# A change to a kernel

A Trainium2 kernel in raw Bass. Each change is traced through the code before it is run; then its result is given, and at the end why.

## The inputs

From the reference program:

~~~python
kernel_name = 'mk_conv_preact_d2_conv_nchw512_e6a6fe'
~~~

The reference program's inputs, by name, type and shape:

~~~text
x: float32 [16, 512, 64, 64]
L0_conv_K_w: float32 [49, 512]
L0_conv_K_b: float32 [49]
L0_conv_conv0_w: float32 [512, 512]
L0_conv_conv0_b: float32 [512]
L0_conv_ln_w: float32 [512, 7, 7]
L0_conv_ln_b: float32 [512, 7, 7]
L0_conv_conv1_w: float32 [512, 512]
L0_conv_conv1_b: float32 [512]
L1_conv_WA: float32 [128, 512]
L1_conv_bA: float32 [128]
L1_conv_WB: float32 [128, 512]
L1_conv_bB: float32 [128]
L1_conv_WV: float32 [128, 512]
L1_conv_bV: float32 [128]
L1_conv_WR: float32 [512, 128]
L1_conv_bR: float32 [512]
~~~

## The kernel

This version passes the check below. Parts that the changes do not touch are left out, as marked.

~~~python
from contextlib import ExitStack
import concourse.bass as bass
from concourse import mybir
F32 = mybir.dt.float32
F16 = mybir.dt.float16
ALU = mybir.AluOpType
ACT = mybir.ActivationFunctionType
AX = mybir.AxisListType
P = 128
B, C, H, W = 16, 512, 64, 64
HW = H * W
CT = C // P
K = 7
KK = K * K
S = 4
PHASES = S * S
A = H // S
PIX = A * A
PHASED = PHASES * 2 * PIX
CHUNK = 512
CHUNKS = HW // CHUNK
GC = P // PHASES
PC = 2 * GC
PAIRS = C // PC
PPT = P // PC
BATCH = 4
NT = HW // P
R = 3
SROW = 16
RCOL = 3 * S
FPAD = 436
RROW = 2 * R * S * SROW
TOEP = 2 * R * R * P
BUILDS = R * S
ROW_BLOCKS = (1, 0, 2)
assert RROW + (S - 1) * (SROW + 1) <= FPAD
GROUP = C // 32
MID = C // 4
QKV = 3 * MID
EPS = 1e-5
K_SCALE = 256.0
W_SCALE = 32.0
X_RING, T_RING, Y_RING, B_RING = 4, 2, 2, 4
OUTS = CT * CHUNKS
O_RING, O_LEAD = 8, 4
POOL_VU = 6
FETCHES = (CT * PHASES - POOL_VU, CT * PHASES)
RAW_SLOTS = 6
NR = 4
LAG = 3
AHEAD = 2 * CT
class Chain:
    def __init__(self, eng, sem, per_image):
        self.eng, self.sem, self.per, self.n, self.i = eng, sem, per_image, 0, None
    def after(self, ins):
        self.n += 1
        ins.then_inc(self.sem, 1)
        self.eng.wait_ge(self.sem, self.n if self.i is None else self.base + self.i * self.per + self.n)
    def loop(self, i):
        if self.i is None:
            self.base = self.n
        self.n, self.i = 0, i
    def close(self):
        assert self.n == self.per, self.n
def conv_attention_program(nc, x, KwT, Kb, c0T, c0b, lnw, lnb, c1T, c1b, w1T, b1, WRT, bR, out):
    DVE_PER = 59
    with ExitStack() as ctx:
        def sb(name, shape, dt):
            return ctx.enter_context(nc.sbuf_tensor(name, shape, dt))
        def sem(name):
            return ctx.enter_context(nc.semaphore(name))
        X = sb("X", [P, CT, HW], F32)
        N = sb("N", [P, CT, PHASED], F16)
        YN = sb("YN", [P, HW], F32)
        CW = YN[:, :].rearrange("p (l t o) -> p l t o", l=2, t=CT)
        V = YN[:, :]
        XS = sb("XS", [P, 2 * X_RING * 2 * PIX], F16)
        XT = XS[:, 0:NR * 2 * C].rearrange("p (r n) -> p r n", r=NR)
        GT = XS[:, 0:2 * C].bitcast(F32)
        GD = XS[:, 2 * C:2 * C + 2 * MID].bitcast(F32)
        RAW = sb("RAW", [P, 2, 2 * BATCH, RROW], F16)
        TW = sb("TW", [P, T_RING, 2 * TOEP], F16)
        YS = sb("YS", [P, Y_RING, CHUNK], F32)
        raw = RAW[:, :, :, :].rearrange("p a b c -> p (a b c)")
        assert RAW_SLOTS * CHUNK * 2 <= 4 * BATCH * RROW
        STG = [raw[:, k * 2 * CHUNK:(k + 1) * 2 * CHUNK].bitcast(F32) for k in range(RAW_SLOTS)] + [
            XS[:, k * 2 * CHUNK:(k + 1) * 2 * CHUNK].bitcast(F32) for k in (2, 3)]
        FR = sb("FR", [P, CT, FPAD], F16)
        FRD = nc.dram_tensor("filters", [C, FPAD], F16)
        filters = FRD.ap().rearrange("(t p) n -> p t n", p=P)
        X1D = nc.dram_tensor("layer0", [C, HW], F32)
        layer0 = X1D.ap().rearrange("(t p) n -> p t n", p=P)
        arena = TW[:, :, :].rearrange("p a b -> p (a b)")
        LGf = arena[:, 0:2 * NT * KK].bitcast(F32)
        LG = LGf.rearrange("p (n k) -> p n k", k=KK)
        EX = arena[:, 2 * NT * KK:4 * NT * KK].rearrange("p (n h k) -> p n h k", h=2, k=KK)
        TB = arena[:, 0:NR * 2 * QKV].bitcast(F32).rearrange("p (r n) -> p r n", r=NR)
        AE = arena[:, NR * 2 * QKV:NR * 4 * QKV].bitcast(F32).rearrange("p (r n) -> p r n", r=NR)
        tail = max(4 * NT * KK, NR * 4 * QKV)
        assert tail + 4 * CHUNK <= T_RING * 2 * TOEP and Y_RING == 2 and NR == 4
        XN = [YS[:, 0, :], YS[:, 1, :],
# ... lines 102 to 104 left out
        WR = sb("WR", [P, C], F32)
        LW, LB = sb("LW", [P, CT, KK], F32), sb("LB", [P, CT, KK], F32)
        KB = sb("KB", [P, KK], F32)
        B1 = sb("B1", [P, QKV], F32)
        C0B, C1B, RB = sb("C0B", [P, CT], F32), sb("C1B", [P, CT], F32), sb("RB", [P, CT], F32)
        ID = sb("ID", [P, P], F32)
        IDh = sb("IDh", [P, P], F16)
        GM = sb("GM", [P, P], F32)
        ONE = sb("ONE", [P, P], F32)
        MK = sb("MK", [P, GC * S], F16)
        F0, F1 = sb("F0", [P, CT, KK], F32), sb("F1", [P, CT, KK], F32)
        ST = sb("ST", [P, CT, 8, 6], F32)
        MV = sb("MV", [P, CT, 2], F32)
        NS = sb("NS", [P, 6, CT], F32)
        NRM = sb("NRM", [P, 2, CT], F32)
        MX4 = sb("MX4", [P, 4, KK], F32)
        MX, MC, DG = sb("MX", [P, KK], F32), sb("MC", [P, 1], F32), sb("DG", [P, KK], F32)
        SE, RD = sb("SE", [P, KK], F32), sb("RD", [P, KK], F32)
        SC, RSC = sb("SC", [P, CT], F32), sb("RSC", [P, CT], F32)
        NM, SS, RR = (sb(n, [P, NR, 2], F32) for n in ("NM", "SS", "RR"))
        bank = [ctx.enter_context(nc.psum_tensor(f"bank{k}", [P, 512], F32)) for k in range(8)]
        half = [b[:, :].bitcast(F16) for b in bank]
        weights_in = sem("weights_in")
        turnstile = sem("turnstile")
# ... lines 129 to 135 left out
        rr_ready = sem("rr_ready")
        dve = sem("dve")
        stats = sem("stats")
        stats_pe = sem("stats_pe")
        stats_in = sem("stats_in")
        var_ready, root_ready = sem("var_ready"), sem("root_ready")
        norm_ready = sem("norm_ready")
        xn_ready, hi_ready, lo_ready = sem("xn_ready"), sem("hi_ready"), sem("lo_ready")
        lg_done, lg_read = sem("lg_done"), sem("lg_read")
        mx_part = sem("mx_part")
        mx_in, mx_pe = sem("mx_in"), sem("mx_pe")
        lg_shifted, e_ready, eh_ready, el_ready = (sem(n) for n in ("lg_shifted", "e_ready", "eh_ready", "el_ready"))
        t_done = sem("t_done")
        t_read = [sem("t_read_even"), sem("t_read_odd")]
        filters_done = sem("filters_done")
        f_in, f_pe = sem("f_in"), sem("f_pe")
        fr_ready = sem("fr_ready")
        fr_stored = sem("fr_stored")
        xs_in = [sem(f"xs_in{k}") for k in range(X_RING)]
        raw_in = [sem(f"raw_in{k}") for k in range(2)]
        raw_pool_in = sem("raw_pool_in")
        toep_ready = sem("toep_ready")
        conv_done = sem("conv_done")
        ys_ready = sem("ys_ready")
        y_in = [sem(f"y_in{k}") for k in range(Y_RING)]
        x1_added = sem("x1_added")
        ab_done, tb_ready, nm_ready, exp_done = (sem(n) for n in ("ab_done", "tb_ready", "nm_ready", "exp_done"))
        a_scaled, v_scaled = sem("a_scaled"), sem("v_scaled")
        gd_done, v_done, v_read = sem("gd_done"), sem("v_done"), sem("v_read")
        gt_in, gt_pe = sem("gt_in"), sem("gt_pe")
        o_done, o_added = sem("o_done"), sem("o_added")
        block = ctx.enter_context(nc.Block())
        def apart(eng):
            eng.sem_inc(turnstile, 1)
        def rows(t, k):
            half, u = divmod(k, S)
            return bass.AP(X, t * HW + (half * H // 2 + u) * W, [[CT * HW, P], [S * W, A // 2], [1, W]])
        def by_column(v):
            return v.rearrange("p (n v) -> p v n", v=S)
        def phased(t, k, lo):
            half, u = divmod(k, S)
            return bass.AP(N, t * PHASED + (u * 2 + lo) * PIX + half * P, [[CT * PHASED, P], [S * 2 * PIX, S], [1, P]])
        def pixels(t, nt, lo):
            half, u, v = nt // 16, nt // 4 % 4, nt % 4
            at = t * PHASED + ((v * S + u) * 2 + lo) * PIX + half * P
            return bass.AP(N, at, [[CT * PHASED, P], [1, P]])
        KTf = YN[:, 0:CT * KK].rearrange("p (t k) -> p t k", t=CT)
        W1f = YN[:, CT * KK:CT * (KK + QKV)].rearrange("p (t k) -> p t k", t=CT)
        def shifted(b, vu):
            v, u = divmod(vu, S)
            return (bass.AP(RAW, (vu * 2 + b % 2) * 2 * BATCH * RROW,
                            [[PHASES * 4 * BATCH * RROW, GC], [RROW, 2 * BATCH], [1, RROW]]),
                    bass.AP(FRD, b * BATCH * PC * FPAD + v * SROW + u, [[FPAD, GC], [GC * FPAD, 2 * BATCH], [1, RROW]]))
        @block.sync
        def _(sp):
            loads = [(KTf, KwT), (W1f, w1T), (WR[:, :], WRT), (LW[:, :, :], lnw), (LB[:, :, :], lnb),
                     (C0B[:, :], c0b), (C1B[:, :], c1b), (RB[:, :], bR),
                     (KB[:, :], Kb.partition_broadcast(P)), (B1[:, :], b1.partition_broadcast(P))]
            for dst, src in loads:
                sp.dma_start(dst, src).then_inc(weights_in, 16)
            def load(i, h):
                for t in range(CT):
                    src = x[bass.ds(i, 1), t * P:(t + 1) * P, h * (HW // 2):(h + 1) * (HW // 2)]
                    sp.dma_start(X[:, t, h * (HW // 2):(h + 1) * (HW // 2)],
                                 src.rearrange("o c n -> (o c) n")).then_inc(x_in[t][h], 16)
            def fetch(i, k):
                t, j = divmod(k, CHUNKS)
                sp.wait_ge(out_stored[k % O_RING], (i * (OUTS // O_RING) + k // O_RING + 1) * 16)
                sp.dma_start(STG[k % O_RING], layer0[:, t, j * CHUNK:(j + 1) * CHUNK]
                             ).then_inc(x1_in[k % O_RING], 16)
            def keep(i, t):
                sp.wait_ge(x1_added, (i * CT + t + 2) * 16)
                sp.dma_start(layer0[:, t, :], X[:, t, :]).then_inc(x1_stored, 16)
            for r in range(O_RING):
                sp.sem_inc(out_stored[r], 16)
            for h in range(2):
                load(0, h)
            sp.wait_ge(weights_split, 1)
            def image(i, more):
                sp.wait_ge(o_done, (i + 1) * OUTS)
                sp.dma_start(CW[:, 0, :, :], c0T).then_inc(cw_in, 16)
                sp.dma_start(CW[:, 1, :, :], c1T).then_inc(cw_in, 16)
                sp.wait_ge(filters_done, i * NT + NT)
                apart(sp)
                def fetch_filters(b):
                    if b == 0:
                        sp.wait_ge(fr_ready, i + 1)
                        sp.dma_start(filters, FR[:, :, :]).then_inc(fr_stored, 16)
                        sp.wait_ge(fr_stored, (i + 1) * 16)
                    if b >= 2:
                        sp.wait_ge(toep_ready, i * PAIRS * BUILDS + ((b - 1) * BATCH + T_RING) * BUILDS)
                    if b == 0:
                        for r in range(RAW_SLOTS):
                            sp.wait_ge(out_stored[r], (i * (OUTS // O_RING) + 1) * 16)
                            apart(sp)
                    apart(sp)
                    for vu in range(PHASES - POOL_VU if b == 0 else PHASES):
                        sp.dma_start(*shifted(b, vu)).then_inc(raw_in[b % 2], 16)
                for k in range(PAIRS):
                    t, q = divmod(k, PPT)
                    sp.wait_ge(conv_done, i * PAIRS + k + 1)
                    for h in range(2):
                        xo, first = (2 * (q % X_RING) + h) * 2 * PIX, q * PC + h * GC
                        sp.dma_start(XS[:, xo:xo + 2 * PIX], bass.AP(N, t * PHASED + first * CT * PHASED,
# ... lines 240 to 244 left out
                    if k % 4 == 1 and k > 4:
                        fetch_filters(k // 4 + 1) if k // 4 + 1 < 2 * CT else None
                    if k >= PPT and k % PPT == 7:
                        keep(i, k // PPT - 1)
                keep(i, CT - 1)
                sp.wait_ge(x1_stored, (i + 1) * CT * 16)
                apart(sp)
                for k in range(O_RING):
                    fetch(i, k)
# ... lines 254 to 264 left out
            with sp.Fori(0, B - 1) as i:
                image(i, True)
            image(B - 1, False)
            for r in range(O_RING):
                sp.wait_ge(out_stored[r], (B * (OUTS // O_RING) + 1) * 16)
        @block.gpsimd
        def _(pool):
            n = 0
            def put(ins):
                nonlocal n
                n += 1
                ins.then_inc(pool_const, 1)
                pool.wait_ge(pool_const, n)
            put(pool.memset(ID[:, :], 0.0))
            put(pool.affine_select(out=ID[:, :], in_=ID[:, :], compare_op=ALU.not_equal, fill=1.0, base=0,
                                   pattern=[[-1, P]], channel_multiplier=1))
            put(pool.tensor_copy(IDh[:, :], ID[:, :]))
            put(pool.memset(ONE[:, :], 1.0))
            for m, size, wide, value in ((GM, GROUP, GROUP, 1.0 / GROUP), (MK, PHASES, S, 1.0)):
                v = m[:, :].rearrange("p (a b) -> p a b", b=wide)
                put(pool.memset(m[:, :], value))
                put(pool.affine_select(out=v, in_=v, compare_op=ALU.is_ge, fill=0.0, base=0,
                                       pattern=[[-size, P // size], [0, wide]], channel_multiplier=1))
                put(pool.affine_select(out=v, in_=v, compare_op=ALU.is_ge, fill=0.0, base=size - 1,
                                       pattern=[[size, P // size], [0, wide]], channel_multiplier=-1))
            put(pool.memset(FR[:, :, :], 0.0))
            assert n == POOL_CONST
            def split(i, layer, k):
                ph, t = divmod(k, CT)
                pool.wait_ge(lo_ready, (i * 2 + layer) * 32 + k + 1)
                apart(pool)
                o = XN[k % NR].rearrange("p (a w) -> p a w", w=W)
                pool.tensor_scalar(o, rows(t, ph), NRM[:, 0, t:t + 1], NRM[:, 1, t:t + 1],
                                   ALU.mult, ALU.add).then_inc(xn_ready, 1)
            def scaled(i, nt):
                s = nt % NR
                pool.wait_ge(rr_ready, i * NT + nt + 1)
                apart(pool)
                pool.tensor_scalar(AE[:, s, 2 * MID:], AE[:, s, 2 * MID:], RR[:, s, 1:2], None, ALU.mult).then_inc(v_scaled, 1)
            def split_image(i):
                pool.wait_ge(norm_ready, i * 2 + 1)
                for k in range(OUTS):
                    split(i, 0, k)
            def image(i, more):
                pool.wait_ge(fr_stored, (i + 1) * 16)
                for r in range(RAW_SLOTS // 2):
                    apart(pool)
                    pool.wait_ge(out_stored[r], (i * (OUTS // O_RING) + 1) * 16)
                apart(pool)
                for vu in range(PHASES - POOL_VU, PHASES):
                    pool.dma_start(*shifted(0, vu)).then_inc(raw_pool_in, 16)
                pool.wait_ge(norm_ready, i * 2 + 2)
                for k in range(AHEAD + 2):
                    split(i, 1, k)
# ... lines 319 to 331 left out
        def _(act):
# ... lines 333 to 336 left out
            def root(k):
                act.wait_ge(var_ready, k)
                act.activation(NS[:, 3, :], NS[:, 2, :], ACT.Sqrt).then_inc(root_ready, 1)
            def split(i, layer, k):
                ph, t = divmod(k, CT)
                act.wait_ge(xn_ready, (i * 2 + layer) * 32 + k + 1)
                act.activation(phased(t, ph, 0), by_column(XN[k % NR]), ACT.Copy).then_inc(hi_ready, 1)
            def transposed(i, nt):
                act.wait_ge(t_done, i * NT + nt + 1)
                if nt >= NR:
                    act.wait_ge(filters_done, i * NT + nt - NR + 1)
                if nt == 2:
                    act.wait_ge(out_stored[6], (i * (OUTS // O_RING) + 1) * 16)
                act.activation(XT[:, nt % NR, :], half[T_BANK[nt % NR]], ACT.Copy).then_inc(t_read[0], 1)
            def split_image(i):
                root(i * 3 + 1)
                for k in range(OUTS):
                    split(i, 0, k)
            def image(i, more):
# ... lines 356 to 366 left out
                with act.Fori(0, CT) as t:
                    for q in range(PPT):
# ... lines 369 to 371 left out
                        act.wait_ge(y_in[s], (i * 16 + t * 4 + q // 2 + 1) * 32)
                        act.activation(YS[:, s, :], bank[q % B_RING][:, :], ACT.Copy).then_inc(ys_ready, 1)
                        act.wait_ge(ys_ready, c + 1 + B_RING)
                        if q == 0:
# ... lines 376 to 382 left out
                def a_scale(nt):
                    s = nt % NR
                    act.wait_ge(rr_ready, i * NT + nt + 1)
                    act.activation(AE[:, s, 0:MID], TB[:, s, 0:MID], ACT.Copy, scale=RR[:, s, 0:1]).then_inc(a_scaled, 1)
                def v_out(q):
                    act.wait_ge(v_done, i * NT + 4 * q + 4)
                    half_, u = divmod(q, S)
                    act.activation(bass.AP(YN, (half_ * H // 2 + u) * W, [[HW, P], [1, S], [S * W, A // 2], [S, A]]),
                                   bank[5 + q % 2][:, :].rearrange("p (v a b) -> p v a b", v=S, b=A),
                                   ACT.Copy).then_inc(v_read, 1)
                for nt in range(NT):
# ... lines 394 to 412 left out
            with act.Fori(0, B - 1) as i:
                image(i, True)
            image(B - 1, False)
        @block.vector
        def _(v):
            ch = Chain(v, dve, DVE_PER)
            v.sem_inc(lo_ready, NR)
            v.sem_inc(x1_added, 16)
            v.sem_inc(o_added, OUTS)
            v.sem_inc(toep_ready, BUILDS * T_RING)
            v.wait_ge(weights_in, 16 * 10)
            for f, h, l, s in ((KTf, KTh, KTl, K_SCALE), (W1f, W1h, W1l, W_SCALE)):
                ch.after(v.tensor_scalar(h[:, :, :], f, s, None, ALU.mult))
                last = v.scalar_tensor_tensor(out=l[:, :, :], in0=f, scalar=s, in1=h[:, :, :],
                                              op0=ALU.mult, op1=ALU.subtract)
                ch.after(last)
            v.sem_inc(weights_split, 1)
            def norm(i, k, n):
                v.sem_inc(stats_in, 1)
                v.wait_ge(stats_pe, i * 6 + 2 * k + 1)
                gm, df, va, ro, y0, tt = (NS[:, j, 0:n] for j in range(6))
                avg = 1.0 if n > 1 else 1.0 / P
                ch.after(v.tensor_scalar(gm, bank[7][:, 0:n], avg, None, ALU.mult))
                ch.after(v.tensor_tensor(df, MV[:, 0:n, 0], gm, ALU.subtract))
                ch.after(v.tensor_tensor(df, df, df, ALU.mult))
                ch.after(v.tensor_tensor(df, df, MV[:, 0:n, 1], ALU.add))
                v.sem_inc(stats_in, 1)
                v.wait_ge(stats_pe, i * 6 + 2 * k + 2)
                v.tensor_scalar(va, bank[7][:, 0:n], avg, EPS, ALU.mult, ALU.add).then_inc(var_ready, 1)
                v.wait_ge(root_ready, i * 3 + k + 1)
                ch.after(v.reciprocal(y0, ro))
                ch.after(v.tensor_tensor(tt, y0, y0, ALU.mult))
                ch.after(v.tensor_tensor(tt, tt, va, ALU.mult))
                ch.after(v.tensor_scalar(tt, tt, -0.5, 1.5, ALU.mult, ALU.add))
                ch.after(v.tensor_tensor(NRM[:, 0, 0:n], y0, tt, ALU.mult))
                ch.after(v.scalar_tensor_tensor(out=NRM[:, 1, 0:n], in0=gm, scalar=-1.0, in1=NRM[:, 0, 0:n],
                                                op0=ALU.mult, op1=ALU.mult))
            def split(i, layer, k):
                ph, t = divmod(k, CT)
                v.wait_ge(hi_ready, (i * 2 + layer) * 32 + k + 1)
                v.tensor_tensor(phased(t, ph, 1), by_column(XN[k % NR]), phased(t, ph, 0),
                                ALU.subtract).then_inc(lo_ready, 1)
            def logits(i, j):
                v.wait_ge(lg_done, i * 4 + j + 1)
                v.scalar_tensor_tensor(
                    out=LG[:, j * 8:(j + 1) * 8, :], in0=bank[j % 2][:, 0:8 * KK].rearrange("p (n k) -> p n k", k=KK),
                    scalar=1.0 / K_SCALE, in1=KB[:, :].unsqueeze(1).to_broadcast([P, 8, KK]),
                    op0=ALU.mult, op1=ALU.add).then_inc(lg_read, 1)
                v.wait_ge(lg_read, i * 4 + j + 1)
                v.tensor_reduce(MX4[:, j, :], LG[:, j * 8:(j + 1) * 8, :].rearrange("p n k -> p k n"), AX.X,
                                ALU.max).then_inc(mx_part, 1)
            def wide(ap2, n):
                return ap2.unsqueeze(2).to_broadcast([P, CT, n])
            def transposed(i, nt):
                v.wait_ge(t_done, i * NT + nt + 1)
                if nt >= NR:
                    v.wait_ge(filters_done, i * NT + nt - NR + 1)
                if nt == 3:
                    v.wait_ge(out_stored[7], (i * (OUTS // O_RING) + 1) * 16)
                v.tensor_copy(XT[:, nt % NR, :], half[T_BANK[nt % NR]]).then_inc(t_read[1], 1)
            def measure_x(i, t, k):
                if k % 4 == 0:
                    v.wait_ge(x_in[t][k // 4], (i + 1) * 16)
                v.bn_stats(ST[:, t, k, :], X[:, t, k * 512:(k + 1) * 512]).then_inc(stats, 1)
            def norm_image(i):
                v.wait_ge(stats, i * 64 + 32)
                for t in range(CT):
                    apart(v)
                    ch.after(v.bn_aggr(MV[:, t, :], ST[:, t, :, :]))
                norm(i, 0, CT)
                v.sem_inc(norm_ready, 1)
            def split_image(i, add_out):
                for ph in range(CHUNKS):
                    for t in range(CT):
                        add_out(ph * CT + t)
                        split(i, 0, ph * CT + t)
                    if ph % 2 == 0 and ph >= 2:
                        logits(i, ph // 2 - 1)
                logits(i, 3)
            def image(i, more):
                ch.loop(i)
                v.wait_ge(mx_part, i * 4 + 4)
                ch.after(v.tensor_reduce(MX[:, :], MX4[:, :, :].rearrange("p n k -> p k n"), AX.X, ALU.max))
                v.sem_inc(mx_in, 1)
                transposed(i, 1)
                v.wait_ge(mx_pe, i * 3 + 1)
                ch.after(v.tensor_reduce(MC[0:KK, :], bank[5][0:KK, 0:P], AX.X, ALU.max))
                ch.after(v.tensor_scalar(DG[0:KK, :], ID[0:KK, 0:KK], MC[0:KK, :], None, ALU.mult))
                v.sem_inc(mx_in, 1)
                v.wait_ge(mx_pe, i * 3 + 2)
                for j in range(5):
                    at = slice(j * 8, (j + 1) * 8)
                    if j < 4:
                        v.tensor_tensor(LG[:, at, :], LG[:, at, :], bank[5][:, 0:KK].unsqueeze(1).to_broadcast([P, 8, KK]),
                                        ALU.subtract).then_inc(lg_shifted, 1)
                    if j >= 1:
                        at = slice((j - 1) * 8, j * 8)
                        v.wait_ge(eh_ready, i * 4 + j)
                        v.tensor_tensor(EX[:, at, 1, :], LG[:, at, :], EX[:, at, 0, :], ALU.subtract).then_inc(el_ready, 1)
                    if j == 2:
                        transposed(i, 3)
                ch.after(v.tensor_reduce(SE[:, :], LG.rearrange("p n k -> p k n"), AX.X, ALU.add))
                v.sem_inc(mx_in, 1)
                for nt in range(5, NT, 2):
                    transposed(i, nt)
                v.wait_ge(mx_pe, i * 3 + 3)
                ch.after(v.reciprocal(RD[:, :], bank[5][:, 0:KK]))
                v.wait_ge(filters_done, (i + 1) * NT)
                acc = bank[4][:, 0:CT * KK].rearrange("p (t k) -> p t k", k=KK)
                ch.after(v.tensor_tensor(F0[:, :, :], acc, RD[:, :].unsqueeze(1).to_broadcast([P, CT, KK]), ALU.mult))
                v.sem_inc(f_in, 1)
                v.wait_ge(f_pe, i * 2 + 1)
                proj = bank[6][:, 0:CT * KK].rearrange("p (t k) -> p t k", k=KK)
                ch.after(v.tensor_tensor(F1[:, :, :], proj, wide(C0B[:, :], KK), ALU.add))
                ch.after(v.bn_stats(ST[:, 0, 0, :], F1[:, :, :].rearrange("p t k -> p (t k)")))
                apart(v)
                ch.after(v.bn_aggr(MV[:, 0, :], ST[:, 0, 0, :]))
                norm(i, 1, 1)
                ch.after(v.tensor_scalar(F1[:, :, :], F1[:, :, :], NRM[:, 0, 0:1], NRM[:, 1, 0:1], ALU.mult, ALU.add))
                ch.after(v.tensor_tensor(F1[:, :, :], F1[:, :, :], LW[:, :, :], ALU.mult))
                ch.after(v.tensor_tensor(F1[:, :, :], F1[:, :, :], LB[:, :, :], ALU.add))
                ch.after(v.tensor_scalar(F0[:, :, :], F1[:, :, :], 0.0, None, ALU.max))
                v.sem_inc(f_in, 1)
                v.wait_ge(f_pe, i * 2 + 2)
                ch.after(v.tensor_tensor(F1[:, :, :], proj, wide(C1B[:, :], KK), ALU.add))
                ch.after(v.tensor_reduce(SC[:, :], F1[:, :, :], AX.X, ALU.max, apply_absolute_value=True))
                ch.after(v.tensor_scalar(SC[:, :], SC[:, :], 1e-30, None, ALU.max))
                ch.after(v.reciprocal(RSC[:, :], SC[:, :]))
                ch.after(v.tensor_tensor(F1[:, :, :], F1[:, :, :], wide(RSC[:, :], KK), ALU.mult))
                cell = [bass.AP(FR, (h * RCOL + 4) * SROW + 4, [[CT * FPAD, P], [FPAD, CT], [SROW, K], [1, K]])
                        for h in range(2)]
                taps = F1[:, :, :].rearrange("p t (a b) -> p t b a", a=K)
                ch.after(v.tensor_copy(cell[0], taps))
                v.tensor_tensor(cell[1], taps, cell[0], ALU.subtract).then_inc(fr_ready, 1)
                def build(k):
                    b = k // BATCH
                    v.wait_ge(raw_in[b % 2], (i * FETCHES[b % 2] + (b // 2 + 1) * PHASES - (0 if b % 2 else POOL_VU)) * 16)
                    if b == 0:
                        v.wait_ge(raw_pool_in, (i + 1) * POOL_VU * 16)
                    v.wait_ge(conv_done, i * PAIRS + k - T_RING + 1 + X_RING)
                    for e in ROW_BLOCKS:
                        for j in range(S):
                            out_ = bass.AP(TW, (k % T_RING) * 2 * TOEP + e * 4 * R * P + j * S,
                                           [[T_RING * 2 * TOEP, P], [P, 4 * R], [PHASES, GC], [1, S]])
                            raw = bass.AP(RAW, (b % 2 * BATCH + k % BATCH) * 2 * RROW + j * SROW + e * S,
                                          [[4 * BATCH * RROW, P], [S * SROW, 4 * R], [0, GC], [1, S]])
                            mask = bass.AP(MK, 0, [[GC * S, P], [0, 4 * R], [S, GC], [1, S]])
                            v.tensor_tensor(out_, raw, mask, ALU.mult).then_inc(toep_ready, 1)
                def add(t, us):
                    for u in us:
                        for j in range(S):
                            xv = bass.AP(X, t * HW + (S - 1 - u) * W + S - 1 - j, [[CT * HW, P], [S * W, A], [S, A]])
                            yv = bass.AP(YN, (j * S + u) * PIX, [[HW, P], [A, A], [1, A]])
                            v.scalar_tensor_tensor(out=xv, in0=yv, scalar=SC[:, t:t + 1], in1=xv,
                                                   op0=ALU.mult, op1=ALU.add).then_inc(x1_added, 1)
                def y_whole(t):
                    for s in range(Y_RING):
                        v.wait_ge(y_in[s], (i * 16 + t * 4 + 5) * 32)
                def measure(t, ks):
                    v.wait_ge(x1_added, (i * CT + t + 2) * 16)
                    for k in ks:
                        v.bn_stats(ST[:, t, k, :], X[:, t, k * 512:(k + 1) * 512]).then_inc(stats, 1)
                for t in range(CT):
                    for q in range(PPT):
                        build(t * PPT + q)
                        if t and q == 2:
                            y_whole(t - 1)
                            add(t - 1, range(2))
                        if t and q == 3:
                            add(t - 1, range(2, 4))
                        if t and q in (4, 5):
                            measure(t - 1, range(4 * (q - 4), 4 * (q - 3)))
                y_whole(CT - 1)
                add(CT - 1, range(4))
                measure(CT - 1, range(8))
                v.wait_ge(stats, i * 64 + 64)
                for t in range(CT):
                    apart(v)
                    ch.after(v.bn_aggr(MV[:, t, :], ST[:, t, :, :]))
                norm(i, 2, CT)
                v.sem_inc(norm_ready, 1)
                for k in range(AHEAD):
                    split(i, 1, k)
                def sums(nt):
                    s = nt % NR
                    v.wait_ge(exp_done, (i * NT + nt + 1) * 2)
                    v.reciprocal(RR[:, s, :], SS[:, s, :]).then_inc(rr_ready, 1)
                measures = [(t, 4 * h + k) for h in range(2) for t in range(CT) for k in range(4)] if more else []
                for nt in range(NT):
                    s = nt % NR
                    v.wait_ge(ab_done, i * NT + nt + 1)
                    if nt >= NR:
                        v.wait_ge(a_scaled, i * NT + nt - NR + 1)
                    v.scalar_tensor_tensor(out=TB[:, s, :], in0=bank[s][:, 0:QKV], scalar=1.0 / W_SCALE, in1=B1[:, :],
                                           op0=ALU.mult, op1=ALU.add).then_inc(tb_ready, 1)
                    v.wait_ge(tb_ready, i * NT + nt + 1)
                    v.tensor_reduce(NM[:, s, :], TB[:, s, MID:].rearrange("p (m k) -> p m k", m=2), AX.X, ALU.max,
                                    negate=True).then_inc(nm_ready, 1)
                    if AHEAD + nt < CT * CHUNKS:
                        split(i, 1, AHEAD + nt)
# ... lines 613 to 618 left out
                v.wait_ge(gd_done, i * NT + NT)
                ch.after(v.tensor_copy(GD, bank[4][:, 0:MID]))
                v.sem_inc(gt_in, 1)
                v.wait_ge(gt_pe, i + 1)
                ch.after(v.tensor_copy(GT, bank[7][:, :]))
                v.sem_inc(gt_in, 1)
                for at in measures:
                    measure_x(i + 1, *at)
                def add_out(k):
                    r = k % O_RING
                    v.wait_ge(x1_in[r], (i * (OUTS // O_RING) + k // O_RING + 1) * 16)
                    v.wait_ge(o_done, (i + 1) * OUTS + k + 1)
                    v.scalar_tensor_tensor(out=STG[r], in0=bank[O_BANK[k % 4]][:, :],
                                           scalar=RB[:, k // CHUNKS:k // CHUNKS + 1], in1=STG[r], op0=ALU.add,
                                           op1=ALU.add).then_inc(o_added, 1)
                if more:
                    norm_image(i + 1)
                    split_image(i + 1, add_out)
                    ch.close()
                else:
                    for k in range(OUTS):
                        add_out(k)
# ... lines 641 to 644 left out
            norm_image(0)
            split_image(0, lambda k: None)
            with v.Fori(0, B - 1) as i:
                image(i, True)
            image(B - 1, False)
        @block.tensor
        def _(pe):
            pe.wait_ge(pool_const, POOL_CONST)
            pe.wait_ge(weights_split, 1)
            pe.sem_inc(conv_done, X_RING)
            pe.sem_inc(o_done, OUTS)
            def average(i, k, m, n):
                for j in range(2):
                    pe.wait_ge(stats_in, i * 6 + 2 * k + j + 1)
                    rhs = MV[:, 0:n, 0] if j == 0 else NS[:, 1, 0:n]
                    pe.matmul(bank[7][:, 0:n], m[:, :], rhs, start=True, stop=True).then_inc(stats_pe, 1)
            def logits_image(i, product):
                average(i, 0, GM, CT)
                for nt in range(NT):
                    j, k = divmod(nt, 8)
                    if nt % 4 == 0:
                        for n in range(4):
                            product(nt + n + len(O_BANK))
                        pe.wait_ge(lo_ready, i * 64 + nt + 4 + NR)
                    if k == 0 and j >= 2:
                        pe.wait_ge(lg_read, i * 4 + j - 1)
                    o = bank[j % 2][:, k * KK:(k + 1) * KK]
                    for t in range(CT):
                        for lo, wt in ((0, KTh), (0, KTl), (1, KTh)):
                            mm = pe.matmul(o, pixels(t, nt, lo), wt[:, t, :],
                                           start=(t == 0 and lo == 0 and wt is KTh), stop=(t == CT - 1 and lo == 1))
                    if k == 7:
                        mm.then_inc(lg_done, 1)
            def image(i, more):
                pe.wait_ge(o_added, (i + 1) * OUTS)
                def turn(nt):
                    if nt in (2, 3):
                        pe.wait_ge(lg_read, i * 4 + nt + 1)
                    if nt >= NR:
                        pe.wait_ge(t_read[nt % 2], i * (NT // 2) + nt // 2 - 1)
                    for t in range(CT):
                        for lo in range(2):
                            a = (t * 2 + lo) * P
                            mm = pe.transpose(half[T_BANK[nt % NR]][:, a:a + P], pixels(t, nt, lo), IDh[:, :])
                    mm.then_inc(t_done, 1)
                for nt in range(NR - 1):
                    turn(nt)
                pe.wait_ge(mx_in, i * 3 + 1)
                apart(pe)
                pe.transpose(bank[5][0:KK, 0:P], MX[:, :], ID[:, :]).then_inc(mx_pe, 1)
                pe.wait_ge(mx_in, i * 3 + 2)
                pe.matmul(bank[5][:, 0:KK], ONE[0:KK, :], DG[0:KK, :], start=True, stop=True).then_inc(mx_pe, 1)
                for nt in range(NT):
                    if nt % 8 == 0:
                        pe.wait_ge(el_ready, i * 4 + nt // 8 + 1)
                    pe.wait_ge(t_read[nt % 2], i * (NT // 2) + nt // 2 + 1)
                    for t in range(CT):
                        for lo, e in ((0, 0), (0, 1), (1, 0)):
                            a = (t * 2 + lo) * P
                            mm = pe.matmul(bank[4][:, t * KK:(t + 1) * KK], XT[:, nt % NR, a:a + P], EX[:, nt, e, :],
                                           start=(nt == 0 and t == 0 and lo == 0 and e == 0), stop=(nt == NT - 1 and lo == 1),
                                           skip_group_check=True)
                    mm.then_inc(filters_done, 1)
                    if nt + NR - 1 < NT:
                        turn(nt + NR - 1)
                pe.wait_ge(mx_in, i * 3 + 3)
                pe.matmul(bank[5][:, 0:KK], ONE[:, :], SE[:, :], start=True, stop=True).then_inc(mx_pe, 1)
                pe.wait_ge(cw_in, (i + 1) * 32)
                for layer in range(2):
                    pe.wait_ge(f_in, i * 2 + layer + 1)
                    for o in range(CT):
                        for t in range(CT):
                            mm = pe.matmul(bank[6][:, o * KK:(o + 1) * KK], CW[:, layer, t, o * P:(o + 1) * P],
                                           F0[:, t, :], start=(t == 0), stop=(t == CT - 1))
                    mm.then_inc(f_pe, 1)
                    if layer == 0:
                        average(i, 1, ONE, 1)
                with pe.Fori(0, CT) as t:
                    for q in range(PPT):
# ... lines 724 to 726 left out
                        for h in range(2):
                            blocks = [(e, f) for e in ROW_BLOCKS for f in (1, 0, 2)]
                            for n, (e, f) in enumerate(blocks):
# ... lines 730 to 732 left out
                                na, nb = A - abs(e - 1), A - abs(f - 1)
                                o = bass.AP(bank[q % B_RING], h * PIX + a0 * A + b0, [[512, P], [A, na], [1, nb]])
                                for wl, xl in ((0, 0), (0, 1), (1, 0)):
                                    at = (q % T_RING) * 2 * TOEP + (((e * 2 + h) * 2 + wl) * R + f) * P
# ... lines 737 to 743 left out
                def attend(nt):
                    s, q = nt % NR, nt // 4
                    pe.wait_ge(a_scaled, i * NT + nt + 1)
                    pe.wait_ge(v_scaled, i * NT + nt + 1)
                    pe.matmul(bank[4][:, 0:MID], AE[:, s, 0:MID], AE[:, s, MID:2 * MID], start=(nt == 0),
                              stop=(nt == NT - 1)).then_inc(gd_done, 1)
                    if nt % 4 == 0 and q >= 2:
                        pe.wait_ge(v_read, i * 8 + q - 1)
                    pe.transpose(bank[5 + q % 2][:, (nt % 4) * P:(nt % 4 + 1) * P], AE[:, s, 2 * MID:],
                                 ID[:, :]).then_inc(v_done, 1)
# ... lines 754 to 767 left out
                pe.wait_ge(gt_in, i * 2 + 1)
                pe.matmul(bank[7][:, :], GD, WR[:, :], start=True, stop=True).then_inc(gt_pe, 1)
                pe.wait_ge(gt_in, i * 2 + 2)
                pe.wait_ge(v_read, i * 8 + 8)
                def product(k):
                    if k >= OUTS:
                        return
                    t, j = divmod(k, CHUNKS)
                    if k >= len(O_BANK):
                        pe.wait_ge(o_added, (i + 1) * OUTS + k - len(O_BANK) + 1)
                    pe.matmul(bank[O_BANK[k % 4]][:, :], GT[:, t * P:(t + 1) * P], V[:, j * CHUNK:(j + 1) * CHUNK],
                              start=True, stop=True).then_inc(o_done, 1)
                for k in range(len(O_BANK)):
                    product(k)
# ... lines 782 to 790 left out
POOL_CONST = 4 + 6 + 1
O_BANK = (2, 3, 5, 6)
T_BANK = (2, 3, 0, 1)
def kernel(**inputs):
# ... lines 795 to 797 left out
    def a(name):
        return np.asarray(inputs[name])
    def tiled(m):
        m = m.reshape(CT, P, -1)
        return np.ascontiguousarray(m.transpose(1, 0, 2))
    def columns(b):
        return np.ascontiguousarray(b.reshape(CT, P).T)
# ... lines 805 to 821 left out
    args = [nc.dram_tensor(n, v.shape, mybir.dt.from_np(v.dtype), kind="ExternalInput").ap() for n, v in arrays.items()]
    args.append(nc.dram_tensor("out", (B, C, HW), F32, kind="ExternalOutput").ap())
# ... lines 824 to 827 left out
~~~

## The check

Each version is built for the chip and then run in the instruction-level simulator with its race detector on. The run must end, and the outputs must be finite and agree with the reference within bounds. A version can fail by a data race, a semaphore race, a deadlock, NaN or inf, wrong values, a read of memory that it has not written, or a refusal by the build. The simulator fills memory that was never written with NaN and refuses most reads of bytes that still belong to an earlier tile. The race detector takes semaphore waits and drains, with what follows from them, as order. Queue order serves between TensorE's matmuls and transposes, except in the row-tile case below; on another engine it does not order a compute instruction's write after an earlier compute instruction's read, whatever the distance. It also counts as data races, when nothing orders them, two engines on one PSUM bank and 32-partition quadrant, reads included; two matmuls from different row tiles of one tiling mode into one bank and quadrant; and two Pool instructions in which different Q7 cores both read or both write the same 16 partitions, the cores being counted from each operand's start partition. A wait on an engine's compute instruction covers its earlier compute instructions. Most reads of SBUF or PSUM bytes last written under another tensor's name are refused, padding included.

## Change 1, to the kernel above

~~~diff
--- before.py
+++ after.py
@@ -53,9 +53,13 @@
     def __init__(self, eng, sem, per_image):
         self.eng, self.sem, self.per, self.n, self.i = eng, sem, per_image, 0, None
     def after(self, ins):
+        self.step(ins)
+        self.eng.wait_ge(self.sem, self.count())
+    def count(self):
+        return self.n if self.i is None else self.base + self.i * self.per + self.n
+    def step(self, ins):
         self.n += 1
         ins.then_inc(self.sem, 1)
-        self.eng.wait_ge(self.sem, self.n if self.i is None else self.base + self.i * self.per + self.n)
     def loop(self, i):
         if self.i is None:
             self.base = self.n
@@ -63,7 +67,7 @@
     def close(self):
         assert self.n == self.per, self.n
 def conv_attention_program(nc, x, KwT, Kb, c0T, c0b, lnw, lnb, c1T, c1b, w1T, b1, WRT, bR, out):
-    DVE_PER = 59
+    DVE_PER = 51
     with ExitStack() as ctx:
         def sb(name, shape, dt):
             return ctx.enter_context(nc.sbuf_tensor(name, shape, dt))
@@ -151,6 +155,7 @@
         f_in, f_pe = sem("f_in"), sem("f_pe")
         fr_ready = sem("fr_ready")
         fr_stored = sem("fr_stored")
+        fr_rest_stored = sem("fr_rest_stored")
         xs_in = [sem(f"xs_in{k}") for k in range(X_RING)]
         raw_in = [sem(f"raw_in{k}") for k in range(2)]
         raw_pool_in = sem("raw_pool_in")
@@ -220,10 +225,13 @@
                 def fetch_filters(b):
                     if b == 0:
                         sp.wait_ge(fr_ready, i + 1)
-                        sp.dma_start(filters, FR[:, :, :]).then_inc(fr_stored, 16)
+                        sp.dma_start(filters[:, 0:1, :], FR[:, 0:1, :]).then_inc(fr_stored, 16)
+                        sp.dma_start(filters[:, 1:, :], FR[:, 1:, :]).then_inc(fr_rest_stored, 16)
                         sp.wait_ge(fr_stored, (i + 1) * 16)
                     if b >= 2:
                         sp.wait_ge(toep_ready, i * PAIRS * BUILDS + ((b - 1) * BATCH + T_RING) * BUILDS)
+                    if b == 2:
+                        sp.wait_ge(fr_rest_stored, (i + 1) * 16)
                     if b == 0:
                         for r in range(RAW_SLOTS):
                             sp.wait_ge(out_stored[r], (i * (OUTS // O_RING) + 1) * 16)
@@ -427,26 +435,36 @@
                                               op0=ALU.mult, op1=ALU.subtract)
                 ch.after(last)
             v.sem_inc(weights_split, 1)
-            def norm(i, k, n):
+            gm, df, va, ro, y0, tt = (NS[:, j, :] for j in range(6))
+            def means(i, k, n, avg):
                 v.sem_inc(stats_in, 1)
                 v.wait_ge(stats_pe, i * 6 + 2 * k + 1)
-                gm, df, va, ro, y0, tt = (NS[:, j, 0:n] for j in range(6))
-                avg = 1.0 if n > 1 else 1.0 / P
-                ch.after(v.tensor_scalar(gm, bank[7][:, 0:n], avg, None, ALU.mult))
-                ch.after(v.tensor_tensor(df, MV[:, 0:n, 0], gm, ALU.subtract))
-                ch.after(v.tensor_tensor(df, df, df, ALU.mult))
-                ch.after(v.tensor_tensor(df, df, MV[:, 0:n, 1], ALU.add))
+                mean = bank[7][:, 0:n]
+                ch.after(v.scalar_tensor_tensor(out=df[:, 0:n], in0=mean, scalar=avg, in1=MV[:, 0:n, 0],
+                                                op0=ALU.mult, op1=ALU.subtract))
+                ch.after(v.tensor_tensor(df[:, 0:n], df[:, 0:n], df[:, 0:n], ALU.mult))
                 v.sem_inc(stats_in, 1)
+                ch.after(v.tensor_scalar(gm[:, 0:n], mean, avg, None, ALU.mult))
+            def inverse_root(i, k, n, avg):
                 v.wait_ge(stats_pe, i * 6 + 2 * k + 2)
-                v.tensor_scalar(va, bank[7][:, 0:n], avg, EPS, ALU.mult, ALU.add).then_inc(var_ready, 1)
+                v.tensor_scalar(va[:, 0:n], bank[7][:, CT:CT + n], avg, EPS, ALU.mult, ALU.add).then_inc(var_ready, 1)
                 v.wait_ge(root_ready, i * 3 + k + 1)
-                ch.after(v.reciprocal(y0, ro))
-                ch.after(v.tensor_tensor(tt, y0, y0, ALU.mult))
-                ch.after(v.tensor_tensor(tt, tt, va, ALU.mult))
-                ch.after(v.tensor_scalar(tt, tt, -0.5, 1.5, ALU.mult, ALU.add))
-                ch.after(v.tensor_tensor(NRM[:, 0, 0:n], y0, tt, ALU.mult))
-                ch.after(v.scalar_tensor_tensor(out=NRM[:, 1, 0:n], in0=gm, scalar=-1.0, in1=NRM[:, 0, 0:n],
+                ch.after(v.reciprocal(y0[:, 0:n], ro[:, 0:n]))
+                ch.after(v.scalar_tensor_tensor(out=tt[:, 0:n], in0=y0[:, 0:n], scalar=-0.5, in1=y0[:, 0:n],
                                                 op0=ALU.mult, op1=ALU.mult))
+                ch.after(v.tensor_tensor(tt[:, 0:n], tt[:, 0:n], va[:, 0:n], ALU.mult))
+                ch.after(v.scalar_tensor_tensor(out=NRM[:, 0, 0:n], in0=tt[:, 0:n], scalar=1.5, in1=y0[:, 0:n],
+                                                op0=ALU.add, op1=ALU.mult))
+            def norm(i, k):
+                apart(v)
+                for t in range(CT):
+                    ch.step(v.bn_aggr(MV[:, t, :], ST[:, t, :, :]))
+                v.wait_ge(dve, ch.count())
+                means(i, k, CT, 1.0)
+                inverse_root(i, k, CT, 1.0)
+                ch.after(v.scalar_tensor_tensor(out=NRM[:, 1, :], in0=gm, scalar=-1.0, in1=NRM[:, 0, :],
+                                                op0=ALU.mult, op1=ALU.mult))
+                v.sem_inc(norm_ready, 1)
             def split(i, layer, k):
                 ph, t = divmod(k, CT)
                 v.wait_ge(hi_ready, (i * 2 + layer) * 32 + k + 1)
@@ -476,11 +494,7 @@
                 v.bn_stats(ST[:, t, k, :], X[:, t, k * 512:(k + 1) * 512]).then_inc(stats, 1)
             def norm_image(i):
                 v.wait_ge(stats, i * 64 + 32)
-                for t in range(CT):
-                    apart(v)
-                    ch.after(v.bn_aggr(MV[:, t, :], ST[:, t, :, :]))
-                norm(i, 0, CT)
-                v.sem_inc(norm_ready, 1)
+                norm(i, 0)
             def split_image(i, add_out):
                 for ph in range(CHUNKS):
                     for t in range(CT):
@@ -527,10 +541,12 @@
                 ch.after(v.bn_stats(ST[:, 0, 0, :], F1[:, :, :].rearrange("p t k -> p (t k)")))
                 apart(v)
                 ch.after(v.bn_aggr(MV[:, 0, :], ST[:, 0, 0, :]))
-                norm(i, 1, 1)
-                ch.after(v.tensor_scalar(F1[:, :, :], F1[:, :, :], NRM[:, 0, 0:1], NRM[:, 1, 0:1], ALU.mult, ALU.add))
-                ch.after(v.tensor_tensor(F1[:, :, :], F1[:, :, :], LW[:, :, :], ALU.mult))
-                ch.after(v.tensor_tensor(F1[:, :, :], F1[:, :, :], LB[:, :, :], ALU.add))
+                means(i, 1, 1, 1.0 / P)
+                ch.after(v.scalar_tensor_tensor(out=F1[:, :, :], in0=F1[:, :, :], scalar=gm[:, 0:1], in1=LW[:, :, :],
+                                                op0=ALU.subtract, op1=ALU.mult))
+                inverse_root(i, 1, 1, 1.0 / P)
+                ch.after(v.scalar_tensor_tensor(out=F1[:, :, :], in0=F1[:, :, :], scalar=NRM[:, 0, 0:1],
+                                                in1=LB[:, :, :], op0=ALU.mult, op1=ALU.add))
                 ch.after(v.tensor_scalar(F0[:, :, :], F1[:, :, :], 0.0, None, ALU.max))
                 v.sem_inc(f_in, 1)
                 v.wait_ge(f_pe, i * 2 + 2)
@@ -538,11 +554,11 @@
                 ch.after(v.tensor_reduce(SC[:, :], F1[:, :, :], AX.X, ALU.max, apply_absolute_value=True))
                 ch.after(v.tensor_scalar(SC[:, :], SC[:, :], 1e-30, None, ALU.max))
                 ch.after(v.reciprocal(RSC[:, :], SC[:, :]))
-                ch.after(v.tensor_tensor(F1[:, :, :], F1[:, :, :], wide(RSC[:, :], KK), ALU.mult))
                 cell = [bass.AP(FR, (h * RCOL + 4) * SROW + 4, [[CT * FPAD, P], [FPAD, CT], [SROW, K], [1, K]])
                         for h in range(2)]
                 taps = F1[:, :, :].rearrange("p t (a b) -> p t b a", a=K)
-                ch.after(v.tensor_copy(cell[0], taps))
+                ch.step(v.tensor_tensor(cell[0], taps, RSC[:, :].unsqueeze(2).unsqueeze(3).to_broadcast([P, CT, K, K]), ALU.mult))
+                ch.after(v.tensor_tensor(F1[:, :, :], F1[:, :, :], wide(RSC[:, :], KK), ALU.mult))
                 v.tensor_tensor(cell[1], taps, cell[0], ALU.subtract).then_inc(fr_ready, 1)
                 def build(k):
                     b = k // BATCH
@@ -586,11 +602,7 @@
                 add(CT - 1, range(4))
                 measure(CT - 1, range(8))
                 v.wait_ge(stats, i * 64 + 64)
-                for t in range(CT):
-                    apart(v)
-                    ch.after(v.bn_aggr(MV[:, t, :], ST[:, t, :, :]))
-                norm(i, 2, CT)
-                v.sem_inc(norm_ready, 1)
+                norm(i, 2)
                 for k in range(AHEAD):
                     split(i, 1, k)
                 def sums(nt):
@@ -654,10 +666,11 @@
             pe.sem_inc(conv_done, X_RING)
             pe.sem_inc(o_done, OUTS)
             def average(i, k, m, n):
-                for j in range(2):
-                    pe.wait_ge(stats_in, i * 6 + 2 * k + j + 1)
-                    rhs = MV[:, 0:n, 0] if j == 0 else NS[:, 1, 0:n]
-                    pe.matmul(bank[7][:, 0:n], m[:, :], rhs, start=True, stop=True).then_inc(stats_pe, 1)
+                pe.wait_ge(stats_in, i * 6 + 2 * k + 1)
+                pe.matmul(bank[7][:, 0:n], m[:, :], MV[:, 0:n, 0], start=True, stop=True).then_inc(stats_pe, 1)
+                pe.matmul(bank[7][:, CT:CT + n], m[:, :], MV[:, 0:n, 1], start=True, stop=False)
+                pe.wait_ge(stats_in, i * 6 + 2 * k + 2)
+                pe.matmul(bank[7][:, CT:CT + n], m[:, :], NS[:, 1, 0:n], start=False, stop=True).then_inc(stats_pe, 1)
             def logits_image(i, product):
                 average(i, 0, GM, CT)
                 for nt in range(NT):
~~~

### Trace

1. Hunks in order.
- `Chain`: `after` is split into `step` (count and increment), `count` (the value) and a wait.
- `DVE_PER` goes from 59 to 51.
- A new semaphore `fr_rest_stored` is added. The store of `FR` to `filters` becomes two DMAs, tile 0 and tiles 1 to 3, with a new wait at `b == 2`.
- `norm` becomes `means`, `inverse_root` and `norm`. These touch `NS`, `MV`, `NRM`, bank 7, `stats_in`, `stats_pe`, `var_ready` and `dve`. The variance is now read from `bank[7][:, CT:CT + n]`.
- `norm_image` and the tail of `image` call the new `norm`.
- The filter norm is refolded over `F1`, `LW` and `LB`.
- `cell[0]` is computed from `F1` and `RSC` by a `step`, then `F1` is scaled in place.
- `average` on TensorE issues three matmuls into bank 7, two of them incrementing.

2. Chain count. The old body is 9 through the first `bn_aggr`, 10 for `norm(i, 1, 1)`, 3 on `F1`, 1 on `F0`, 6 through `tensor_copy`, 14 for the second layer's norm, 2 for `GD` and `GT`, and 14 for `norm_image`: 59. The new body is 9, then `means` 3 (12), `F1` (13), `inverse_root` 4 (17), `F1` (18), `F0` (19), `F1`, `SC`, `SC`, `RSC` (23), `step` and `after` (25), `norm` 4+3+4+1 (37), `GD` and `GT` (39), `norm` 12 (51). This equals 51, so the assertion in `close` holds and the waits in the loop line up.

3. Filter store. `PC` is 16 and `BATCH` is 4, so `shifted(b, vu)` starts at channel 64·b and covers 64 channels. Batches 0 and 1 read channels 0 to 127, exactly tile 0. Does any batch read tiles 1 to 3 before they land? `fetch_filters(2)` first waits `fr_rest_stored` at (i+1)·16, and later batches follow on the same issuing queue. Pool fetches only batch 0 after `fr_stored`. Each semaphore takes one DMA per image, so its values are 16 and 32 for images 0 and 1, and no partial counts mix. The place where `fetch_filters(1)` is called is among the left-out lines, but it follows batch 0's wait in any case if it follows batch 0.

4. The four `bn_aggr` steps. They write different slices `MV[:, t, :]` and read different slices of `ST`. A single wait on `ch.count()` covers the last and its predecessors. Only one `apart(v)` now precedes them, but their outputs are disjoint, so nothing needs order between them.

5. Accumulation in bank 7. The first matmul writes columns 0 to n−1 with `start=True`. The second writes columns `CT` to `CT+n−1` with `start=True`, which clears the bank's bits but not its data. The third, `start=False`, finds the bits of its own columns set and adds. The Trainium skill's page on PSUM states that `first_mm` clears bits over the whole 2 KiB bank and leaves data. The mean in columns 0 to n−1 therefore survives, and the sum is E[var] + E[df²], as before. The values are right if the order holds.

6. Order on bank 7, image 0, k = 0, n = 4. DVE raises `stats_in` to 1 and waits `stats_pe` at 1. TensorE passes `pe.wait_ge(stats_in, 1)`, issues matmul one with `.then_inc(stats_pe, 1)`, and then, with no wait, `pe.matmul(bank[7][:, CT:CT + n], m[:, :], MV[:, 0:n, 1], start=True, stop=False)`, which increments nothing. `stats_pe` = 1 comes from the first matmul's completion and says nothing of the second. DVE then runs `scalar_tensor_tensor` with `in0=mean`, where `mean = bank[7][:, 0:n]`. Does anything order the second matmul's write with this read? The next common semaphore is `stats_in` = 2, which comes after the read on DVE and after the second matmul on TensorE. Nothing orders the pair.

7. Do different columns save it? All outputs span 128 partitions of bank 7, so all four quadrants are shared. The Trainium skill's PSUM page says two engines on one bank and quadrant collide even at disjoint columns, and the check counts that as a data race.

8. The third matmul. DVE issues `v.sem_inc(stats_in, 1)` before `ch.after(v.tensor_scalar(gm[:, 0:n], mean, avg, None, ALU.mult))`. TensorE's wait for `stats_in` at 2 is then satisfied while `gm` still has to read bank 7, and the third matmul writes that bank. In the old code the `gm` read stood before the increment with a chain wait. This is a second unordered pair, again on every norm: k = 0, 1 and 2 in every image.

9. Filter scaling. `ch.step(v.tensor_tensor(cell[0], taps, ...))` reads `F1` through `taps`, with no wait after it. The next instruction, `v.tensor_tensor(F1[:, :, :], F1[:, :, :], wide(RSC...), ALU.mult)`, writes `F1`. This is a write after an earlier read on DVE, which queue order does not order under the check. The wait in `after` comes only behind the write. It is a third race, met later, inside `image(0)`. The later `cell[1]` subtraction is safe, since that wait covers both instructions.

10. Remaining checks. In `inverse_root`, −0.5·y0², times va, plus 1.5, times y0 equals the old Newton step. The refolding (F1 − gm)·LW·r + LB equals ((F1·r − gm·r)·LW) + LB. `gm[:, 0:1]` is written and waited on before it is used as a scalar. Each DVE instruction has at most one PSUM tensor input. The waits on `stats_in` and `stats_pe` reach 2 per norm on both sides, so no wait starves.

11. Weighing. Values, counts and progress hold. The first fault met is in `norm_image(0)`: TensorE's second matmul into bank 7 against DVE's read of the mean, unordered on every schedule, followed at once by the third matmul against the `gm` read. The `F1` race comes later and is of the same class. The forecast is a data race report on bank 7.

Verdict before the run: it fails with a data race (chance of passing: 3 in 100).

### Result

The version failed with a data race.

~~~text
PsumBankConflict: PSUM bank conflict (core 0): DVE READ(bank7) and the earlier PE WRITE(bank7) both use PSUM bank 7, partitions 0-31, and nothing orders them: the earlier instruction is PE instruction #2 and engine DVE is only synchronized with PE instructions through #1.
Prior Instruction I-6441 :  PE Matmult out=[dt.float32@bank7_set+4:[[512, 128], [1, 4]]] in=[dt.float32@MV_set+1:[[8, 128], [2, 4]], dt.float32@GM_set:[[128, 128], [1, 128]]] start_tensor_calc=True stop_tensor_calc=False tile_size=(128, 128) tile_position=(0, 0) 
Current Instruction I-3401 : DVE TensorScalarPtr wait:S[stats_pe]>=1 out=[dt.float32@NS_set+4:[[24, 128], [1, 4]]] in=[dt.float32@bank7_set:[[512, 128], [1, 4]], 1, dt.float32@MV_set:[[8, 128], [2, 4]]] op0=AluOpType.mult reverse0=False op1=AluOpType.subtract reverse1=False apply_transpose=False is_tensor_scalar_addr=False is_scalar_tensor_tensor=True is_tensor_tensor_scan=False negate_second_output=False  update:S[dve]++1
~~~

## Trying a fix

Step 6 found it: I-6441 is the second matmul (`bank7_set+4`, PE #2), I-3401 the `df` read, synchronized only through #1. Order must separate TensorE's later writes from both mean reads, including step 8's `gm`. Step 9's `F1` pair needs a wait too.

~~~diff
--- before.py
+++ after.py
@@ -444,6 +444,6 @@
                                                 op0=ALU.mult, op1=ALU.subtract))
                 ch.after(v.tensor_tensor(df[:, 0:n], df[:, 0:n], df[:, 0:n], ALU.mult))
+                ch.after(v.tensor_scalar(gm[:, 0:n], mean, avg, None, ALU.mult))
                 v.sem_inc(stats_in, 1)
-                ch.after(v.tensor_scalar(gm[:, 0:n], mean, avg, None, ALU.mult))
             def inverse_root(i, k, n, avg):
                 v.wait_ge(stats_pe, i * 6 + 2 * k + 2)
@@ -558,5 +558,5 @@
                         for h in range(2)]
                 taps = F1[:, :, :].rearrange("p t (a b) -> p t b a", a=K)
-                ch.step(v.tensor_tensor(cell[0], taps, RSC[:, :].unsqueeze(2).unsqueeze(3).to_broadcast([P, CT, K, K]), ALU.mult))
+                ch.after(v.tensor_tensor(cell[0], taps, RSC[:, :].unsqueeze(2).unsqueeze(3).to_broadcast([P, CT, K, K]), ALU.mult))
                 ch.after(v.tensor_tensor(F1[:, :, :], F1[:, :, :], wide(RSC[:, :], KK), ALU.mult))
                 v.tensor_tensor(cell[1], taps, cell[0], ALU.subtract).then_inc(fr_ready, 1)
@@ -669,6 +669,6 @@
                 pe.wait_ge(stats_in, i * 6 + 2 * k + 1)
                 pe.matmul(bank[7][:, 0:n], m[:, :], MV[:, 0:n, 0], start=True, stop=True).then_inc(stats_pe, 1)
+                pe.wait_ge(stats_in, i * 6 + 2 * k + 2)
                 pe.matmul(bank[7][:, CT:CT + n], m[:, :], MV[:, 0:n, 1], start=True, stop=False)
-                pe.wait_ge(stats_in, i * 6 + 2 * k + 2)
                 pe.matmul(bank[7][:, CT:CT + n], m[:, :], NS[:, 1, 0:n], start=False, stop=True).then_inc(stats_pe, 1)
             def logits_image(i, product):
~~~

Both matmuls into columns `CT` and up now follow `stats_in` at 2, which DVE raises only after the waits behind `df` and `gm`. The accumulating pair stays together and keeps the mean's data. `after` in place of `step` puts a wait before `F1` is overwritten and leaves the count at 51. Neither semaphore gains an increment, and TensorE's moved wait still stands behind the first matmul, whose `stats_pe` increment DVE awaits before it raises `stats_in` to 2, so progress holds. The remaining risk is a hidden fault in the split filter store or at a left-out line. Chance of passing: 87 in 100.

The patched version passed the check.

The run confirms that the three edits together pass; none was tested alone, and the patched version was not run on a chip. They cure the races by order. Given up are the early issue of the `MV[:, 0:n, 1]` matmul, the `gm` read behind the second `stats_in` increment, and back-to-back filter scaling. The `MV` matmul could instead keep its place and carry the first `stats_pe` increment.

## Why change 1 failed

The rule is the checker's, echoed by the Trainium skill's PSUM page: two engines on one bank and 32-partition quadrant need an order. Before the change, the only matmul of the norm ahead of the one read of the mean from bank 7 carried the increment, and the next waited for a `stats_in` raised behind that read. `F1` was scaled first and then only read. A run on a chip could go wrong too: that page reports a matmul write against a VectorE read raising `PSUM_COLLISION` with wrong data when they overlap in time.

The trace in hindsight. The forecast was right, and step 6 decided it, with step 7 closing the disjoint-column doubt. Step 2's total of 51 for the chain holds, and the repair keeps it. Step 3 leaned on left-out lines for where `fetch_filters(1)` is called, and said so. The failing run settles the bank 7 pair only. The third matmul against the `gm` read (step 8) and the `F1` overwrite (step 9) were not run to a report; the patched version has neither, since `gm` is read before the increment and a wait stands before the overwrite of `F1`.

To carry over. When a matmul is added to a PSUM bank after the one that carries the increment, check that it is ordered with every other engine's access to the quadrants it writes in that bank, whatever columns each uses: either the reader's wait covers it, or it waits for the read, as in the patch. Likewise check that no such read stands behind the increment that releases the next matmul, unless something else orders the two.
